# A change to a kernel

A Trainium2 kernel in raw Bass. Each change is traced through the code before it is run; then its result is given, and at the end why.

## The inputs

The reference program's inputs, by name, type and shape:

~~~text
x: float32 [64, 32, 256]
itok_B_1_198: int32 [64]
itok_B_0_7: int32 [64]
itok_B_0_6: int32 [64]
itok_B_0_15: int32 [64]
L0_cond_weights: float32 [200, 32, 32]
L0_attn_Wq: float32 [2048, 256]
L0_attn_Wk: float32 [2048, 256]
L0_attn_Wv: float32 [2048, 256]
L0_attn_Wg: float32 [2048, 256]
L0_attn_Wo: float32 [256, 2048]
L0_attn_Ws1: float32 [16, 256]
L0_attn_Ws2: float32 [1024, 16]
L0_attn_bs2: float32 [1024]
L0_attn_g_norm_weight: float32 [128]
L0_cond2_Wg: float32 [256, 1024]
L0_cond2_Wu: float32 [256, 1024]
L0_cond2_Wd: float32 [1024, 256]
L0_cond2_Ag: float32 [8, 256, 16]
L0_cond2_Bg: float32 [8, 16, 1024]
L0_cond2_Au: float32 [8, 256, 16]
L0_cond2_Bu: float32 [8, 16, 1024]
L0_cond2_Ad: float32 [8, 1024, 16]
L0_cond2_Bd: float32 [8, 16, 256]
L0_ffn_w1: float32 [682, 256]
L0_ffn_w3: float32 [682, 256]
L0_ffn_w2: float32 [256, 682]
L1_cond_W: float32 [256, 256]
L1_cond_A: float32 [8, 16, 256]
L1_cond_Bm: float32 [8, 256, 16]
L1_cond_scalings: float32 [8]
L1_attn_W_qkv: float32 [256, 768]
L1_attn_b_qkv: float32 [768]
L1_attn_W_dense: float32 [256, 256]
L1_attn_b_dense: float32 [256]
L1_cond2_W: float32 [16, 256, 256]
L1_cond2_b: float32 [16, 256]
L1_ffn_w_gate_up: float32 [1408, 256]
L1_ffn_w_down: float32 [256, 704]
~~~

## The kernel

This version passes the check below. Parts that the changes do not touch are left out, as marked.

~~~python
from contextlib import ExitStack
import concourse.bass as bass
from concourse import mybir
from concourse.bass import ds
F32 = mybir.dt.float32
F32R = mybir.dt.float32r
BF16 = mybir.dt.bfloat16
I32 = mybir.dt.int32
ALU = mybir.AluOpType
ACT = mybir.ActivationFunctionType
AX = mybir.AxisListType
P = 128
B, T, D = 64, 32, 256
BPG = P // T
G = B // BPG
KD = D // P
H0, DK, M0 = 16, 128, 64
HQ = 4
NQ = H0 // HQ
QW = HQ * DK
SW = HQ * M0
RS = 16
STEPS = NQ * G
SLICE = KD * 4 * QW // G
RING = 4
LEAD = G + 1
CLAMP = 32.0
RMS_EPS = 1e-5
def attention0(nc, k, xres, x, cond, wcond, w_slices, wo, ws1, ws2b, gnorm, rope_cos, rope_sin, maskA, mask01):
    with ExitStack() as ctx:
        sb, psum, sem = k.tools(ctx)
        ident = k.ident
        hsT = sb("hsT", [P, KD, G * P])
        uT = sb("uT", [RS + 1, G * P])
        w_raw = sb("w_raw", [P, RING, SLICE])
        w_hi = sb("w_hi", [P, 2, KD * 4 * QW], F32R)
        w_lo = sb("w_lo", [P, 2, KD * 4 * QW], F32R)
        w_o = sb("w_o", [P, H0, D])
        w_s1 = sb("w_s1", [P, KD, RS])
        w_s2 = sb("w_s2", [RS + 1, H0 * M0])
        gn_col = sb("gn_col", [P, 1])
        cosb = sb("cosb", [P, QW])
        sinb = sb("sinb", [P, QW])
        mA = sb("mA", [P, QW])
        m01 = sb("m01", [P, QW])
        idx = sb("idx", [1, B], I32)
        xg = [sb(f"xg{i}", [P, D]) for i in range(2)]
        bd = [sb(f"bd{i}", [P, P]) for i in range(2)]
        hs_hi = sb("hs_hi", [P, KD, P], F32R)
        hs_lo = sb("hs_lo", [P, KD, P], F32R)
        u_st = sb("u_st", [RS + 1, P])
        tq = [sb(f"tq{i}", [P, QW]) for i in range(2)]
        tk = [sb(f"tk{i}", [P, QW]) for i in range(2)]
        q_r = sb("q_r", [P, QW])
        k_r = sb("k_r", [P, QW])
        qT_s = sb("qT_s", [P, QW])
        kT_s = sb("kT_s", [P, QW])
        v_s = sb("v_s", [P, 2, QW])
        th = sb("th", [P, QW])
        gs = sb("gs", [P, 2, QW])
        sclip = sb("sclip", [P, SW])
        es = sb("es", [P, SW])
        enz = sb("enz", [P, SW])
        esT_s = sb("esT_s", [P, SW])
        am = sb("am", [P, QW])
        ok = sb("ok", [P, SW])
        oksh = sb("oksh", [P, SW])
        ex = sb("ex", [P, SW])
        exz = sb("exz", [P, SW])
        pr = sb("pr", [P, SW])
        mx = sb("mx", [P, HQ])
        sm = sb("sm", [P, HQ])
        rsm = sb("rsm", [P, HQ])
        pT_s = sb("pT_s", [P, SW])
        w2m = sb("w2m", [P, QW])
        sq = sb("sq", [P, QW])
        ms = sb("ms", [P, HQ])
        mse = sb("mse", [P, HQ])
        mhalf = sb("mhalf", [P, HQ])
        rstd = sb("rstd", [P, HQ])
        og1 = sb("og1", [P, QW])
        og = sb("og", [P, QW])
        ogT_s = sb("ogT_s", [P, QW])
        PJ = [psum(f"PJ{i}", [P, QW]) for i in range(2)]
        TA = psum("TA", [P, QW])
        TB = psum("TB", [P, QW])
        AW = psum("AW", [P, QW])
        SC = psum("SC", [P, QW])
        OE = psum("OE", [P, QW])
        OO = psum("OO", [P, QW])
        def heads(ap, n=HQ):
            return ap.rearrange("p (h d) -> p h d", h=n)
        def halves(ap):
            return ap.rearrange("p (h s d) -> p h s d", h=HQ, s=2)
        def pairs(ap):
            return ap.rearrange("p (a e d) -> p a e d", a=HQ // 2, e=2)
        ld = sem("ld")
        xg_in = [sem(f"xg_in{i}") for i in range(2)]
        bd_in = [sem(f"bd_in{i}") for i in range(2)]
        bd_zero = sem("bd_zero")
        u_ones = sem("u_ones")
        hsT_mm = sem("hsT_mm")
        hsT_ev = sem("hsT_ev")
        uT_mm = sem("uT_mm")
        uT_ev = sem("uT_ev")
        consts = sem("consts")
        wo_scaled = sem("wo_scaled")
        w_in = [sem(f"w_in{r}") for r in range(RING)]
        hs_first, u_copied, hs_second = sem("hs_first"), sem("u_copied"), sem("hs_second")
        w_next = sem("w_next")
        w_first, w_second, w_lead = sem("w_first"), sem("w_second"), sem("w_lead")
        early = sem("early")
        q_mm, k_mm, v_mm, g_mm = sem("q_mm"), sem("k_mm"), sem("v_mm"), sem("g_mm")
        s_mm, cum_mm = sem("s_mm"), sem("cum_mm")
        q_rot, k_rot = sem("q_rot"), sem("k_rot")
        q_add, k_add = sem("q_add"), sem("k_add")
        qT_tr, kT_tr, esT_tr, pT_tr, ogT_tr = [sem(n) for n in ("qT_tr", "kT_tr", "esT_tr", "pT_tr", "ogT_tr")]
        qT_ev, kT_ev, esT_ev, pT_ev, ogT_ev = [sem(n) for n in ("qT_ev", "kT_ev", "esT_ev", "pT_ev", "ogT_ev")]
        v_ev = sem("v_ev")
        s_clip, s_exp, z_rec = sem("s_clip"), sem("s_exp"), sem("z_rec")
        a_mm, a_mask = sem("a_mm"), sem("a_mask")
        ok_mm, ok_z, ok_max, ok_sub, ok_exp = [sem(n) for n in ("ok_mm", "ok_z", "ok_max", "ok_sub", "ok_exp")]
        p_sum, p_rec, p_z, p_norm = sem("p_sum"), sem("p_rec"), sem("p_z"), sem("p_norm")
        w2_mm, w2_mask = sem("w2_mm"), sem("w2_mask")
        o_mm, o_sq, o_ms, o_eps, o_rstd, o_gate, o_norm = [
            sem(n) for n in ("o_mm", "o_sq", "o_ms", "o_eps", "o_rstd", "o_gate", "o_norm")]
        g_tanh, g_silu = sem("g_tanh"), sem("g_silu")
        y_mm, y_add = sem("y_mm"), sem("y_add")
        block = ctx.enter_context(nc.Block())
        def load_xw(eng, i, e):
            g = i * 2 + e
            if not isinstance(i, int):
                eng.wait_ge(hsT_mm, g - 1)
            eng.dma_start(xg[e][:, :], x[ds(g * P, P), :]).then_inc(xg_in[e], 16)
            for b in range(BPG):
                w = eng.value_load(idx[0:1, ds(g * BPG + b, 1)], min_val=0, max_val=wcond.shape[0] - 1)
                blk = bd[e][b * T:(b + 1) * T, b * T:(b + 1) * T]
                eng.dma_start(blk, wcond[ds(w, 1), :, :].rearrange("a c d -> (a c) d")).then_inc(bd_in[e], 16)
        LOADS = 8
        @block.sync
        def _(sp):
            sp.dma_start(idx[:, :], cond.unsqueeze(0)).then_inc(early, 16)
            sp.dma_start(w_s1[:, :, :], ws1).then_inc(early, 16)
            sp.wait_ge(early, 32)
            sp.wait_ge(bd_zero, 2)
            load_xw(sp, 0, 0)
            load_xw(sp, 0, 1)
            with sp.Fori(1, G // 2) as i:
                load_xw(sp, i, 0)
                load_xw(sp, i, 1)
            for to, of in ((w_s2, ws2b), (cosb, rope_cos), (sinb, rope_sin), (mA, maskA), (m01, mask01), (gn_col, gnorm)):
                sp.dma_start(to[:, :], of).then_inc(ld, 16)
            sp.dma_start(w_o[:, :, :], wo).then_inc(ld, 16)
            sp.dma_start(xres[:, :, :], x.rearrange("(g p) d -> p g d", p=P)).then_inc(ld, 16)
            for n in range(LEAD):
                if n >= RING:
                    sp.wait_ge(w_lead, n - RING + 1)
                sp.dma_start(w_raw[:, n % RING, :], w_slices[n, :, :]).then_inc(w_in[n % RING], 16)
            def load_slice(n, landed, split):
                sp.wait_ge(w_next, landed)
                sp.wait_ge(w_second, split)
                sp.dma_start(w_raw[:, n % RING, :], w_slices[ds(n, 1), :, :].rearrange("a p n -> (a p) n")).then_inc(w_next, 16)
            sp.wait_ge(w_lead, G - 1)
            sp.wait_ge(w_second, 1)
            sp.dma_start(w_raw[:, LEAD % RING, :], w_slices[LEAD, :, :]).then_inc(w_next, 16)
            load_slice(LEAD + 1, 16, 1)
            with sp.Fori(LEAD + 2, STEPS) as n:
                load_slice(n, sp.snap((n - LEAD) * 16), sp.snap(n - RING - G + 2))
        @block.gpsimd
        def _(pool):
            for i in range(2):
                pool.memset(bd[i][:, :], 0.0).then_inc(bd_zero, 1)
            pool.memset(uT[:, :], 1.0).then_inc(u_ones, 1)
            pool.memset(mhalf[:, :], -0.5).then_inc(consts, 1)
            pool.wait_ge(consts, 1)
            pool.wait_ge(ld, 16 * LOADS)
            pool.tensor_scalar(w_o[:, :, :], w_o[:, :, :], gn_col[:, 0:1], 0.5, ALU.mult, ALU.mult).then_inc(wo_scaled, 1)
            def split(n):
                slot, cols = n // G % 2, ds(n % G * SLICE, SLICE)
                pool.wait_ge(w_first, n + 1)
                pool.tensor_tensor(w_lo[:, slot, cols], w_raw[:, n % RING, :], w_hi[:, slot, cols].bitcast(F32),
                                   ALU.subtract).then_inc(w_second, 1)
            def rotate_q(i):
                pool.wait_ge(q_rot, i + 1)
                pool.wait_ge(qT_tr, i)
                pool.tensor_tensor(q_r[:, :], tq[0][:, :], tq[1][:, :], ALU.add).then_inc(q_add, 1)
            def rotate_k(i):
                pool.wait_ge(k_rot, i + 1)
                pool.wait_ge(kT_tr, i)
                pool.tensor_tensor(k_r[:, :], tk[0][:, :], tk[1][:, :], ALU.add).then_inc(k_add, 1)
            def norm(i):
                pool.wait_ge(o_eps, i + 1)
                pool.tensor_tensor(rstd[:, :], mse[:, :], mhalf[:, :], ALU.pow).then_inc(o_rstd, 1)
                pool.wait_ge(o_rstd, i + 1)
                pool.wait_ge(o_gate, i + 1)
                pool.wait_ge(ogT_tr, i)
                pool.tensor_tensor(heads(og[:, :]), heads(og1[:, :]),
                                   rstd[:, :].unsqueeze(2).to_broadcast([P, HQ, DK]), ALU.mult).then_inc(o_norm, 1)
            def step(i, nxt, more):
                if nxt:
                    rotate_q(i + 1)
                pool.wait_ge(ok_exp, i + 1)
                pool.tensor_tensor(exz[:, :], ex[:, :], enz[:, :], ALU.mult).then_inc(p_z, 1)
                if nxt:
                    rotate_k(i + 1)
                if more:
                    split(i + LEAD)
                norm(i)
            split(G - 1)
            split(G)
            rotate_q(0)
            rotate_k(0)
            step(0, True, True)
            with pool.Fori(1, STEPS - LEAD) as i:
                step(i, True, True)
            with pool.Fori(STEPS - LEAD, STEPS - 1) as i:
                step(i, True, False)
            step(STEPS - 1, False, False)
        @block.tensor
        def _(pe):
            def hs_group(i, e):
                g = i * 2 + e
                pe.wait_ge(xg_in[e], 16 * (i + 1))
                pe.wait_ge(bd_in[e], 64 * (i + 1))
                if not isinstance(i, int):
                    pe.wait_ge(hsT_ev, g - 1)
                for c in range(KD):
                    m = pe.matmul(PJ[e][:, c * P:(c + 1) * P], xg[e][:, c * P:(c + 1) * P], bd[e][:, :],
                                  start=True, stop=True)
                m.then_inc(hsT_mm, 1)
            hs_group(0, 0)
            hs_group(0, 1)
            with pe.Fori(1, G // 2) as i:
                hs_group(i, 0)
                hs_group(i, 1)
            pe.wait_ge(hsT_ev, G)
            pe.wait_ge(early, 32)
            for n in range(4):
                for c in range(KD):
                    m = pe.matmul([TA, TB, AW, SC][n][0:RS, :], w_s1[:, c, :], hsT[:, c, n * 512:(n + 1) * 512],
                                  start=(c == 0), stop=(c == KD - 1))
                m.then_inc(uT_mm, 1)
            def project(i, n, bank, done):
                slot = i // G % 2
                terms = [(h, w, c) for c in range(KD) for h, w in ((hs_hi, w_hi), (hs_lo, w_hi), (hs_hi, w_lo))]
                for j, (h, w, c) in enumerate(terms):
                    m = pe.matmul(bank[:, :], h[:, c, :], w[:, slot, (c * 4 + n) * QW:(c * 4 + n + 1) * QW],
                                  start=(j == 0), stop=(j == len(terms) - 1))
                m.then_inc(done, 1)
            def proj_q(i):
                pe.wait_ge(hs_second, i + 1)
                pe.wait_ge(w_second, i // G * G + 1)
                pe.wait_ge(v_ev, i)
                project(i, 0, PJ[0], q_mm)
            def proj_k(i):
                pe.wait_ge(g_silu, i)
                project(i, 1, PJ[1], k_mm)
            def proj_v(i):
                pe.wait_ge(q_rot, i + 1)
                project(i, 2, PJ[0], v_mm)
            def slots(i):
                pe.wait_ge(u_copied, i + 1)
                pe.wait_ge(z_rec, i)
                pe.matmul(SC[:, 0:SW], u_st[:, :], w_s2[:, ds(i // G * SW, SW)], start=True, stop=True).then_inc(s_mm, 1)
            def proj_g(i):
                pe.wait_ge(k_rot, i + 1)
                project(i, 3, PJ[1], g_mm)
            def running(i):
                pe.wait_ge(s_exp, i + 1)
                pe.matmul(SC[:, SW:2 * SW], m01[:, 0:P], es[:, :], start=True, stop=True).then_inc(cum_mm, 1)
            def turn(bank, src, n, done):
                for h in range(n):
                    m = pe.transpose(bank[:, h * P:(h + 1) * P], src[:, h * P:(h + 1) * P], ident[:, :])
                m.then_inc(done, 1)
            def step(i, nxt, prev):
                pe.wait_ge(q_add, i + 1)
                pe.wait_ge(pT_ev, i)
                turn(TA, q_r, HQ, qT_tr)
                pe.wait_ge(k_add, i + 1)
                pe.wait_ge(w2_mask, i)
                turn(TB, k_r, HQ, kT_tr)
                if nxt:
                    proj_q(i + 1)
                pe.wait_ge(s_exp, i + 1)
                pe.wait_ge(y_add, i - 1) if prev else None
                for h in range(SW // P):
                    m = pe.transpose(OE[:, SW + h * P:SW + (h + 1) * P], es[:, h * P:(h + 1) * P], ident[:, :])
                m.then_inc(esT_tr, 1)
                pe.wait_ge(qT_ev, i + 1)
                pe.wait_ge(kT_ev, i + 1)
                for h in range(HQ):
                    hp = slice(h * P, (h + 1) * P)
                    m = pe.matmul(AW[:, hp], kT_s[:, hp], qT_s[:, hp], start=True, stop=True)
                m.then_inc(a_mm, 1)
                if nxt:
                    proj_k(i + 1)
                if prev:
                    pe.wait_ge(o_norm, i)
                    turn(TB, og, HQ, ogT_tr)
                pe.wait_ge(a_mask, i + 1)
                pe.wait_ge(esT_ev, i + 1)
                for h in range(HQ):
                    m = pe.matmul(OE[:, h * M0:(h + 1) * M0], am[:, h * P:(h + 1) * P], es[:, h * M0:(h + 1) * M0],
                                  start=True, stop=True)
                m.then_inc(ok_mm, 1)
                if nxt:
                    proj_v(i + 1)
                    slots(i + 1)
                if prev:
                    heads_out(i - 1, i + 1)
                if nxt:
                    running(i + 1)
                pe.wait_ge(p_norm, i + 1)
                for h in range(SW // P):
                    m = pe.transpose(TA[:, h * P:(h + 1) * P], pr[:, h * P:(h + 1) * P], ident[:, :])
                m.then_inc(pT_tr, 1)
                pe.wait_ge(pT_ev, i + 1)
                pe.wait_ge(esT_ev, i + 1)
                pe.wait_ge(ogT_ev, i)
                for h in range(HQ):
                    rows, col = slice(h % 2 * M0, (h % 2 + 1) * M0), slice(h // 2 * P, (h // 2 + 1) * P)
                    m = pe.matmul([AW, TB][h % 2][:, col], esT_s[rows, col], pT_s[rows, col], start=True, stop=True)
                m.then_inc(w2_mm, 1)
                if nxt:
                    proj_g(i + 1)
                pe.wait_ge(w2_mask, i + 1)
                pe.wait_ge(v_ev, i + 1)
                for h in range(HQ):
                    m = pe.matmul(OO[:, h * P:(h + 1) * P], w2m[:, h * P:(h + 1) * P], v_s[:, i % 2, h * P:(h + 1) * P],
                                  start=True, stop=True)
                m.then_inc(o_mm, 1)
            def heads_out(i, oks):
                pe.wait_ge(ogT_ev, i + 1)
                pe.wait_ge(ok_z, oks)
                pe.wait_ge(wo_scaled, 1)
                for h in range(HQ):
                    m = pe.matmul(OE[:, 0:D], ogT_s[:, h * P:(h + 1) * P], w_o[:, ds(i // G * HQ + h, 1), :],
                                  start=(h == 0), stop=(h == HQ - 1))
                m.then_inc(y_mm, 1)
            pe.wait_ge(ld, 16 * LOADS)
            proj_q(0)
            proj_k(0)
            proj_v(0)
            slots(0)
            proj_g(0)
            running(0)
            step(0, True, False)
            step(1, True, True)
            with pe.Fori(2, STEPS - 1) as i:
                step(i, True, True)
            step(STEPS - 1, False, True)
            pe.wait_ge(o_norm, STEPS)
            turn(TB, og, HQ, ogT_tr)
            heads_out(STEPS - 1, STEPS)
        @block.scalar
        def _(act):
            def copy(out_, in_, ready, n, done):
                act.wait_ge(ready, n)
                act.activation(out_, in_, ACT.Copy).then_inc(done, 1)
            def v_out(i):
                copy(v_s[:, i % 2, :], PJ[0][:, :], v_mm, i + 1, v_ev)
            def s_e(i):
                act.wait_ge(s_clip, i + 1)
                act.activation(es[:, :], sclip[:, :], ACT.Exp).then_inc(s_exp, 1)
            def g_t(i):
                act.wait_ge(g_mm, i + 1)
                act.wait_ge(g_silu, i)
                act.activation(th[:, :], PJ[1][:, :], ACT.Tanh, scale=0.5).then_inc(g_tanh, 1)
            def stationaries(i):
                g = i % G
                if not isinstance(i, int) or i > 0:
                    act.wait_ge(g_mm, i)
                    act.wait_ge(hs_second, i)
                act.activation(hs_hi[:, :, :], hsT[:, :, ds(g * P, P)], ACT.Copy).then_inc(hs_first, 1)
                act.activation(u_st[:, :], uT[:, ds(g * P, P)], ACT.Copy).then_inc(u_copied, 1)
            def split(n):
                slot, cols = n // G % 2, ds(n % G * SLICE, SLICE)
                act.activation(w_hi[:, slot, cols], w_raw[:, n % RING, :], ACT.Copy).then_inc(w_first, 1)
            def step(i, nxt, prev, more=False, far=True):
                copy(qT_s[:, :], TA[:, :], qT_tr, i + 1, qT_ev)
                copy(kT_s[:, :], TB[:, :], kT_tr, i + 1, kT_ev)
                copy(esT_s[:, :], OE[:, SW:2 * SW], esT_tr, i + 1, esT_ev)
                if more:
                    act.wait_ge(g_mm, i + 1)
                    act.wait_ge(w_next, 16 * (i + 1))
                    split(i + LEAD)
                if prev:
                    copy(ogT_s[:, :], TB[:, :], ogT_tr, i, ogT_ev)
# ... lines 389 to 400 left out
                act.activation(sq[:, :], OO[:, :], ACT.Square).then_inc(o_sq, 1)
            for n in range(LEAD):
                act.wait_ge(w_in[n % RING], 16 * (n // RING + 1))
                split(n)
            act.wait_ge(hsT_ev, G)
            act.wait_ge(uT_ev, 4)
# ... lines 407 to 411 left out
            step(0, True, False, True)
            with act.Fori(1, STEPS - LEAD) as i:
                step(i, True, True, True)
            with act.Fori(STEPS - LEAD, STEPS - 2) as i:
                step(i, True, True)
            step(STEPS - 2, True, True, False, False)
            step(STEPS - 1, False, True)
            copy(ogT_s[:, :], TB[:, :], ogT_tr, STEPS, ogT_ev)
        @block.vector
        def _(dve):
            def hs_out(i, e):
                g = i * 2 + e
                dve.wait_ge(hsT_mm, g + 1)
                dve.tensor_copy(hsT[:, :, ds(g * P, P)], PJ[e][:, 0:D].rearrange("p (c r) -> p c r", c=KD)).then_inc(hsT_ev, 1)
            with dve.Fori(0, G // 2) as i:
                hs_out(i, 0)
                hs_out(i, 1)
# ... lines 429 to 432 left out
            for n in range(G - 1):
                dve.wait_ge(w_first, n + 1)
                dve.tensor_tensor(w_lo[:, 0, n * SLICE:(n + 1) * SLICE], w_raw[:, n % RING, :],
                                  w_hi[:, 0, n * SLICE:(n + 1) * SLICE].bitcast(F32), ALU.subtract).then_inc(w_lead, 1)
            dve.wait_ge(ld, 16 * LOADS)
            def hs_rest(i):
                dve.wait_ge(hs_first, i + 1)
                dve.tensor_tensor(hs_lo[:, :, :], hsT[:, :, ds(i % G * P, P)], hs_hi[:, :, :].bitcast(F32),
                                  ALU.subtract).then_inc(hs_second, 1)
            def rope(i, bank, ready, t, added, done):
                dve.wait_ge(ready, i + 1)
                if not isinstance(i, int) or i > 0:
                    dve.wait_ge(added, i)
                dve.tensor_tensor(t[0][:, :], bank[:, :], cosb[:, :], ALU.mult)
                dve.tensor_tensor(halves(t[1][:, :]), halves(bank[:, :])[:, :, ::-1, :], halves(sinb[:, :]),
                                  ALU.mult).then_inc(done, 1)
            def clip(i):
                dve.wait_ge(s_mm, i + 1)
                dve.tensor_scalar(sclip[:, :], SC[:, 0:SW], CLAMP, -CLAMP, ALU.min, ALU.max).then_inc(s_clip, 1)
            def z(i):
                dve.wait_ge(cum_mm, i + 1)
                dve.reciprocal(enz[:, :], SC[:, SW:2 * SW]).then_inc(z_rec, 1)
            def silu(i):
                dve.wait_ge(g_tanh, i + 1)
                dve.scalar_tensor_tensor(out=gs[:, i % 2, :], in0=th[:, :], scalar=1.0, in1=PJ[1][:, :],
                                         op0=ALU.add, op1=ALU.mult).then_inc(g_silu, 1)
            def per_head(ap):
                return ap[:, :].unsqueeze(2).to_broadcast([P, HQ, M0])
            def y_out(i):
                dve.wait_ge(y_mm, i + 1)
                xr = xres[:, ds(i % G, 1), :].rearrange("p a d -> p (a d)")
                dve.tensor_tensor(xr, OE[:, 0:D], xr, ALU.add).then_inc(y_add, 1)
# ... lines 465 to 517 left out
            step(0, True, False)
            with dve.Fori(1, STEPS - 2) as i:
                step(i, True, True)
            step(STEPS - 2, True, True, False)
            step(STEPS - 1, False, True)
            y_out(STEPS - 1)
def mlp0(nc, k, xres, idx, wg, wu, wd, ag, au, ad, bg, bu, bd, w1, w3, w2):
    F = wg.shape[2]
    FC = F // P
    W = 512
    RG = W // P
    NS = B * T // W
    BS = W // T
    H = w1.shape[2]
    HC = -(-H // P)
# ... lines 533 to 535 left out
    with ExitStack() as ctx:
# ... lines 537 to 558 left out
        (ld, nrm, ones_set, idx_cast, hot_set, x_copy, xT_tr, xT_ev, u_mm, u_mask, gate_mm, up_mm, tanh, t_mul, h_mul,
         dn_mm, ad_mm, ad_mask, z_mm, z_ev, x_add) = [sem("m0_" + n) for n in (
            "ld nrm ones_set idx_cast hot_set x_copy xT_tr xT_ev u_mm u_mask gate_mm up_mm tanh t_mul h_mul "
            "dn_mm ad_mm ad_mask z_mm z_ev x_add").split()]
        tern_abs, tern_sum, tern_scl, tern_hi, tern_done = [sem("m0_" + n) for n in (
            "tern_abs tern_sum tern_scl tern_hi tern_done").split()]
        h1_mm, h3_mm, f_tanh, f_t, f_h, f_dn = [sem("m0_" + n) for n in "h1_mm h3_mm f_tanh f_t f_h f_dn".split()]
        block = ctx.enter_context(nc.Block())
        loads = [(w1_s, w1), (w3_s, w3), (w2_s[:, 0:full, :], w2[0:full * P, :].rearrange("(c p) d -> p c d", p=P)),
# ... lines 568 to 570 left out
        def _(sp):
            sp.dma_start(idx_i[:, :], idx.partition_broadcast(P)).then_inc(ld, 16)
            for to, of in loads:
                sp.dma_start(to if isinstance(to, bass.AP) else to[tuple([slice(None)] * len(of.shape))], of).then_inc(ld, 16)
        LD = 16 * (1 + len(loads))
        @block.gpsimd
        def _(pool):
            pool.memset(ones[:, :], 1.0).then_inc(ones_set, 1)
            pool.memset(sums[:, :], 0.0).then_inc(ones_set, 1)
        @block.tensor
        def _(pe):
            pe.wait_ge(ld, LD)
            pe.wait_ge(ones_set, 2)
            pe.wait_ge(tern_abs, 1)
            pe.matmul(bank[7][:, 0:4], ones[:, :], sums[:, :], start=True, stop=True).then_inc(tern_sum, 1)
            pe.wait_ge(tern_done, 1)
            with pe.Fori(0, NS) as i:
                pe.wait_ge(x_copy, i + 1)
                for c in range(KD):
                    for r in range(RG):
                        m = pe.transpose(bank[c][:, r * P:(r + 1) * P], x_st[:, r, c * P:(c + 1) * P], k.ident[:, :])
                m.then_inc(xT_tr, 1)
                pe.wait_ge(xT_ev, i + 1)
                for n, a in enumerate((ag_s, au_s)):
                    for c in range(KD):
                        m = pe.matmul(bank[2 + n][:, :], a[:, c, :], xT[:, c, :], start=(c == 0), stop=(c == KD - 1))
                m.then_inc(u_mm, 1)
                pe.wait_ge(u_mask, i + 1)
                def down(m):
                    pe.wait_ge(h_mul, i * FC + m + 1)
                    for c in range(KD):
                        pe.matmul(bank[4 + c][:, :], wd_s[:, m, c * P:(c + 1) * P], hT[:, m % 2, :],
                                  start=(m == 0), stop=False)
                    q = pe.matmul(bank[6][:, :], ad_s[:, m, :], hT[:, m % 2, :], start=(m == 0), stop=(m == FC - 1))
                    q.then_inc(dn_mm, 1)
                for m in range(FC):
                    cols = slice(m * P, (m + 1) * P)
                    if m >= 2:
                        pe.wait_ge(h_mul, i * FC + m - 1)
                    for n, (w, bb, u, done) in enumerate(((wg_s, bg_s, ugm, gate_mm), (wu_s, bu_s, uum, up_mm))):
                        for c in range(KD):
                            pe.matmul(bank[2 * n + m % 2][:, :], w[:, c, cols], xT[:, c, :], start=(c == 0), stop=False)
                        pe.matmul(bank[2 * n + m % 2][:, :], bb[:, cols], u[:, :], start=False, stop=True).then_inc(done, 1)
                    if m >= 1:
                        down(m - 1)
                down(FC - 1)
                pe.wait_ge(ad_mask, i + 1)
                for c in range(KD):
                    m = pe.matmul(bank[4 + c][:, :], bd_s[:, c * P:(c + 1) * P], adm[:, :], start=False, stop=True)
                m.then_inc(z_mm, 1)
                pe.wait_ge(z_ev, 2 * (i + 1))
                def fdown(m):
                    pe.wait_ge(f_h, i * HC + m + 1)
                    for r in range(RG):
                        q = pe.matmul(bank[4 + r][:, 0:D], hT[0:hw[m], m % 2, r * P:(r + 1) * P], hi2[0:hw[m], m, :],
                                      start=(m == 0), stop=(m == HC - 1))
                    q.then_inc(f_dn, 1)
                for m in range(HC):
                    cols = slice(m * P, m * P + hw[m])
                    if m >= 2:
                        pe.wait_ge(f_h, i * HC + m - 1)
                    for n, (w, done) in enumerate(((hi1, h1_mm), (hi3, h3_mm))):
                        for c in range(KD):
                            q = pe.matmul(bank[2 * n + m % 2][0:hw[m], :], w[:, c, cols], zT[:, c, :],
                                          start=(c == 0), stop=(c == KD - 1))
                        q.then_inc(done, 1)
                    if m >= 1:
                        fdown(m - 1)
                fdown(HC - 1)
        @block.scalar
        def _(act):
            with act.Fori(0, NS) as i:
                act.wait_ge(x_copy, i + 1)
                act.wait_ge(xT_tr, i + 1)
                for c in range(KD):
                    m = act.activation(xT[:, c, :], bank[c][:, :], ACT.Copy)
                m.then_inc(xT_ev, 1)
                for m in range(FC):
                    act.wait_ge(gate_mm, i * FC + m + 1)
                    act.activation(th[:, m % 2, :], bank[m % 2][:, :], ACT.Tanh, scale=0.5).then_inc(tanh, 1)
                act.wait_ge(z_mm, i + 1)
                for c in range(KD):
                    act.activation(zT[:, c, :], bank[4 + c][:, :], ACT.Copy, scale=0.5).then_inc(z_ev, 1)
                for m in range(HC):
                    act.wait_ge(h1_mm, i * HC + m + 1)
                    act.activation(th[0:hw[m], m % 2, :], bank[m % 2][0:hw[m], :], ACT.Tanh,
                                   scale=scl[0:hw[m], 6:7]).then_inc(f_tanh, 1)
        @block.vector
        def _(dve):
# ... lines 660 to 670 left out
            def link(ins):
                ins.then_inc(nrm, 1)
                n[0] += 1
                dve.wait_ge(nrm, n[0])
# ... lines 675 to 689 left out
            def spread(i):
                return hot[:, ds(i * BS, BS)].unsqueeze(2).to_broadcast([P, BS, T])
            def rows(ap):
                return ap.rearrange("p (b t) -> p b t", t=T)
            with dve.Fori(0, NS) as i:
                dve.tensor_copy(x_st[:, :, :], xres[:, ds(i * RG, RG), :]).then_inc(x_copy, 1)
                dve.wait_ge(u_mm, i + 1)
# ... lines 697 to 725 left out
def attention1(nc, k, xres, idx, wc, aa, bm, scal, wqkv, bqkv, wden, bden, cneg, rcos, rsin):
    HD, NH = 16, 16
    NB4 = 4
    with ExitStack() as ctx:
# ... lines 730 to 746 left out
        S = psum("S3", [P, 4, 4, P])
        A = psum("A3", [P, 512])
        QK = psum("QK3", [P, 512])
        KT = psum("KT3", [P, 512])
        O = psum("O3", [P, 512])
        (ld, ones_set, idx_cast, hot_eq, hot_set, x_copy, xT_tr, xT_ev, a_mm, a_mask, c_mm, cT_ev, qk_mm, v_mm, qk_add,
         v_add, r_cos, r_sin, r_sum, qT_tr, kT_tr, qT_ev, kT_ev, s_mm, s_cut, s_max, s_sub, s_exp, s_sum, s_rec, e_tr,
         o_mm, o_nrm, oT_tr, oT_ev, y_mm, y_add, pads) = [sem("a1_" + n) for n in (
            "ld ones_set idx_cast hot_eq hot_set x_copy xT_tr xT_ev a_mm a_mask c_mm cT_ev qk_mm v_mm qk_add "
            "v_add r_cos r_sin r_sum qT_tr kT_tr qT_ev kT_ev s_mm s_cut s_max s_sub s_exp s_sum s_rec e_tr "
            "o_mm o_nrm oT_tr oT_ev y_mm y_add pads").split()]
        loads = [(wc_s, wc), (aa_s, aa), (bm_s, bm), (wqkv_s, wqkv), (wden_s, wden), (scal_s, scal), (cneg_s, cneg),
                 (rcos_s, rcos), (rsin_s, rsin)]
        LD = 16 * (3 + len(loads))
        block = ctx.enter_context(nc.Block())
        @block.sync
        def _(sp):
            sp.dma_start(idx_i[:, :], idx.partition_broadcast(P)).then_inc(ld, 16)
            sp.dma_start(bqkv_s[:, :], bqkv.partition_broadcast(P)).then_inc(ld, 16)
            sp.dma_start(bden_s[:, :], bden.unsqueeze(0)).then_inc(ld, 16)
            for to, of in loads:
                sp.dma_start(to[tuple([slice(None)] * len(of.shape))], of).then_inc(ld, 16)
        @block.gpsimd
        def _(pool):
            pool.memset(ones[:, :], 1.0).then_inc(ones_set, 1)
            pool.memset(qk[:, :, :], 0.0).then_inc(pads, 1)
            pool.memset(eT[:, :, :], 0.0).then_inc(pads, 1)
            pool.wait_ge(ld, LD)
            def front(g):
                pool.wait_ge(qk_add, g + 1)
                rot = qk[:, :, 0:4]
                swapped = rot.rearrange("p h (s d) -> p h s d", s=2)[:, :, ::-1, :]
                cos = rcos_s[:, :].unsqueeze(1).to_broadcast([P, 2 * NH, 4])
                sin = rsin_s[:, :].rearrange("p (s d) -> p s d", s=2).unsqueeze(1).to_broadcast([P, 2 * NH, 2, 2])
                pool.tensor_tensor(r1[:, :, :], rot, cos, ALU.mult).then_inc(r_cos, 1)
                pool.tensor_tensor(r2[:, :, :].rearrange("p h (s d) -> p h s d", s=2), swapped, sin, ALU.mult).then_inc(r_sin, 1)
                pool.wait_ge(r_cos, g + 1)
                pool.wait_ge(r_sin, g + 1)
                pool.tensor_tensor(rot, r1[:, :, :], r2[:, :, :], ALU.add).then_inc(r_sum, 1)
            with pool.Fori(0, G) as g:
                front(g)
        @block.tensor
        def _(pe):
# ... lines 790 to 816 left out
            def turn_qk(g):
                pe.wait_ge(r_sum, g + 1)
                for n, (bank, done) in enumerate(((QK, qT_tr), (KT, kT_tr))):
                    if n == 1:
                        pe.wait_ge(kT_ev, g)
                    for a in range(4):
                        src = qk[:, n * NH + 4 * a:n * NH + 4 * a + 4, :].rearrange("p h d -> p (h d)")
                        m = pe.transpose(bank[:, a * P:(a + 1) * P], src, k.ident[:, :])
                    m.then_inc(done, 1)
            def scores(g):
                pe.wait_ge(qT_ev, g + 1)
                pe.wait_ge(kT_ev, g + 1)
                pe.wait_ge(s_cut, g)
                for a in range(4):
                    for b in range(4):
                        rows = slice(32 * b, 32 * b + HD)
                        m = pe.matmul(S[:, b, a, :], qT[rows, a, :], kT[rows, a, :], start=True, stop=True,
                                      tile_position=(32 * b, 0))
                m.then_inc(s_mm, 1)
# ... lines 836 to 852 left out
            def step(g):
                front(g + 1)
                turn_qk(g + 1)
                scores(g + 1)
                back(g)
# ... lines 858 to 860 left out
            step(0)
            with pe.Fori(1, G - 1) as g:
                step(g)
            back(G - 1)
        @block.scalar
        def _(act):
            def front(g):
                act.activation(x_st[:, :], xres[:, ds(g, 1), :].rearrange("p a d -> p (a d)"), ACT.Copy).then_inc(x_copy, 1)
                act.wait_ge(xT_tr, g + 1)
                act.activation(xT[:, :, :].rearrange("p c r -> p (c r)"), A[:, 0:D], ACT.Copy).then_inc(xT_ev, 1)
                act.wait_ge(c_mm, g + 1)
                act.activation(cT[:, :, :].rearrange("p c r -> p (c r)"), A[:, 0:D], ACT.Copy).then_inc(cT_ev, 1)
                for t_, bank, tr, ev in ((qT, QK, qT_tr, qT_ev), (kT, KT, kT_tr, kT_ev)):
                    act.wait_ge(tr, g + 1)
                    act.wait_ge(s_mm, g)
                    act.activation(t_[:, :, :].rearrange("p c r -> p (c r)"), bank[:, :], ACT.Copy).then_inc(ev, 1)
            def soft(g):
                act.wait_ge(s_sub, g + 1)
                act.activation(ex[:, :, :], sh[:, :, :], ACT.Exp, scale=HD ** -0.5).then_inc(s_exp, 1)
            def back(g):
                act.wait_ge(oT_tr, g + 1)
                act.activation(oT[:, :, :].rearrange("p c r -> p (c r)"), O[:, 0:D], ACT.Copy).then_inc(oT_ev, 1)
            front(0)
            with act.Fori(0, G - 1) as g:
                soft(g)
                front(g + 1)
                back(g)
            soft(G - 1)
            back(G - 1)
        @block.vector
        def _(dve):
# ... lines 892 to 897 left out
            def heads(ap):
                return ap.rearrange("p (h d) -> p h d", d=HD)
            def front(g):
                dve.wait_ge(a_mm, g + 1)
                dve.tensor_tensor(am_[:, :].rearrange("p (b t) -> p b t", t=T), A[:, 0:P].rearrange("p (b t) -> p b t", t=T),
                                  hot[:, ds(g * BPG, BPG)].unsqueeze(2).to_broadcast([P, BPG, T]), ALU.mult).then_inc(a_mask, 1)
            def front2(g):
                dve.wait_ge(qk_mm, g + 1)
                dve.tensor_tensor(qk[:, :, 0:HD], heads(QK[:, :]), heads(bqkv_s[:, 0:2 * D]), ALU.add).then_inc(qk_add, 1)
                dve.wait_ge(v_mm, g + 1)
                dve.tensor_tensor(v[:, g % 2, :], A[:, 0:D], bqkv_s[:, 2 * D:3 * D], ALU.add).then_inc(v_add, 1)
            def cut(g):
                dve.wait_ge(s_mm, g + 1)
                for b in range(BPG):
                    q = slice(b * T, (b + 1) * T)
                    m = dve.tensor_tensor(s[q, :, :], S[q, :, :, q].rearrange("p b a j -> p (b a) j"),
                                          cneg_s[q, :].unsqueeze(1).to_broadcast([T, NH, T]), ALU.add)
                m.then_inc(s_cut, 1)
            def soft(g):
                dve.wait_ge(s_cut, g + 1)
                dve.tensor_reduce(mx[:, :], s[:, :, :], AX.X, ALU.max).then_inc(s_max, 1)
                dve.wait_ge(s_max, g + 1)
                dve.tensor_tensor(sh[:, :, :], s[:, :, :], mx[:, :].unsqueeze(2).to_broadcast([P, NH, T]),
                                  ALU.subtract).then_inc(s_sub, 1)
            def soft2(g):
                dve.wait_ge(s_exp, g + 1)
                for b in range(BPG):
                    q = slice(b * T, (b + 1) * T)
                    m = dve.transpose(eT[q, :, q], ex[q, :, :])
                m.then_inc(e_tr, 1)
                dve.tensor_reduce(sm[:, :], ex[:, :, :], AX.X, ALU.add).then_inc(s_sum, 1)
                dve.wait_ge(s_sum, g + 1)
                dve.reciprocal(rs[:, :].rearrange("p (a b) -> p b a", b=4), sm[:, :].rearrange("p (b a) -> p b a", b=4)).then_inc(s_rec, 1)
            def back(g):
                dve.wait_ge(o_mm, g + 1)
                dve.wait_ge(s_rec, g + 1)
                dve.tensor_tensor(heads(o[:, :]), heads(O[:, 0:D]), rs[:, :].unsqueeze(2).to_broadcast([P, NH, HD]),
                                  ALU.mult).then_inc(o_nrm, 1)
                dve.wait_ge(y_mm, g + 1)
                xr = xres[:, ds(g, 1), :].rearrange("p a d -> p (a d)")
                dve.tensor_tensor(xr, O[:, 0:D], xr, ALU.add).then_inc(y_add, 1)
# ... lines 939 to 941 left out
            soft(0)
            with dve.Fori(0, G - 1) as g:
                front(g + 1)
                soft2(g)
# ... lines 946 to 951 left out
def mlp1(nc, k, xres, out, idx, we, be, w1, w2):
    NE = be.shape[0]
# ... lines 954 to 956 left out
    HC = -(-I1 // P)
    hw = [min(P, I1 - m * P) for m in range(HC)]
    QMAX, QEPS = 127.0, 1e-8
    RND = 12582912.0
    with ExitStack() as ctx:
# ... lines 962 to 983 left out
        XT, Y, YT, GU, HT, DN = (psum("XT4", [P, 512]), psum("Y4", [P, 512]), psum("YT4", [P, 1024], BF16),
                                 psum("GU4", [P, 1536]), psum("HT4", [P, 1024], BF16), psum("DN4", [P, 512]))
        (ld, wq_abs, wq_scale, wq_rec, wq_eps, wq_rnd, wq_clip, wq_int, wq_tr, wq_ev, dg_set, dg_mm, dg_ev, ones_set, z_set, idx_cast,
         hot_set, hot_copy, x_copy, xT_tr, xT_ev, y_mm, y_ev, y_abs, y_sc, y_rec, y_rnd, y_clip, y_int, y_tr, yT_ev, gu_mm,
         gu_ev, sxh, g_tanh, g_t, h_mul, h_abs, sxx, h_sc, h_sc2, h_sc3, h_rec, h_rs, h_rnd, h_clip, h_int, h_tr, hT_ev, d_mm, d_ev, x_add, st) = [
            sem("m1_" + n) for n in (
            "ld wq_abs wq_scale wq_rec wq_eps wq_rnd wq_clip wq_int wq_tr wq_ev dg_set dg_mm dg_ev ones_set z_set idx_cast "
            "hot_set hot_copy x_copy xT_tr xT_ev y_mm y_ev y_abs y_sc y_rec y_rnd y_clip y_int y_tr yT_ev gu_mm "
            "gu_ev sxh g_tanh g_t h_mul h_abs sxx h_sc h_sc2 h_sc3 h_rec h_rs h_rnd h_clip h_int h_tr hT_ev d_mm d_ev x_add st").split()]
        st2 = [st, sem("m1_st_odd")]
        loads = [(w1_s[:, :, :], w1.rearrange("(c p) d -> p c d", p=P)), (w2_s[:, :, :], w2.rearrange("(c p) d -> p c d", p=P)),
                 (be_s[:, :], be), (we_s[:, :, :, :], we)]
        LD = 16 * (1 + len(loads))
        NT = R1 * KD + R2 * HC
        NDG = R1 + R2
# ... lines 999 to 1004 left out
        def _(sp):
            sp.dma_start(idx_i[:, :], idx.partition_broadcast(NE)).then_inc(ld, 16)
            for to, of in loads:
                sp.dma_start(to, of).then_inc(ld, 16)
            def store(i, e):
                sp.wait_ge(x_add, i * 2 + e + 1)
                sp.dma_start(out[ds((i * 2 + e) * P, P), :], xo[:, e, :]).then_inc(st2[e], 16)
            with sp.Fori(0, G // 2) as i:
                store(i, 0)
                store(i, 1)
            for e in range(2):
                sp.wait_ge(st2[e], 16 * (G // 2))
        @block.gpsimd
        def _(pool):
            pool.memset(ones[:, :], 1.0).then_inc(ones_set, 1)
            pool.memset(xTm[:, :, :, :], 0.0).then_inc(z_set, 1)
            pool.tensor_copy(idb[:, :], k.ident[:, :]).then_inc(ones_set, 1)
            pool.wait_ge(hot_set, 1)
            def stationary(g):
                pool.wait_ge(y_mm, g)
                pool.tensor_copy(hot_st[:, :, :], hot[:, ds(g * BPG, BPG)].unsqueeze(2).to_broadcast([NE, BPG, T])).then_inc(hot_copy, 1)
            stationary(0)
            with pool.Fori(1, G) as g:
                stationary(g)
        @block.tensor
        def _(pe):
# ... lines 1031 to 1059 left out
            def gate_up(g):
                pe.wait_ge(y_int, g + 1)
                for c in range(KD):
                    m = pe.transpose(YT[:, c * P:(c + 1) * P], yq[:, c * P:(c + 1) * P], idb[:, :])
                m.then_inc(y_tr, 1)
                pe.wait_ge(yT_ev, g + 1)
                pe.wait_ge(gu_ev, g)
                for n in range(0, R1 * P, 512):
                    cols = slice(n, min(n + 512, R1 * P))
                    for c in range(KD):
                        m = pe.matmul(GU[:, cols], yqT[:, c, :], w1qT[:, c, cols], start=(c == 0), stop=(c == KD - 1))
                m.then_inc(gu_mm, 1)
            def back(g):
                pe.wait_ge(h_int, g + 1)
                for m in range(HC):
                    q = pe.transpose(HT[0:hw[m], m * P:(m + 1) * P], hq[:, m * P:m * P + hw[m]], idb[:, :])
                q.then_inc(h_tr, 1)
                pe.wait_ge(hT_ev, g + 1)
                pe.wait_ge(d_ev, g)
                for m in range(HC):
                    q = pe.matmul(DN[:, 0:D], hqT[0:hw[m], m, :], w2qT[0:hw[m], m, :], start=(m == 0), stop=(m == HC - 1))
                q.then_inc(d_mm, 1)
            front(0)
            gate_up(0)
            def step(g):
                front(g + 1)
                back(g)
                gate_up(g + 1)
            step(0)
            with pe.Fori(1, G - 1) as g:
                step(g)
            back(G - 1)
        @block.scalar
        def _(act):
            act.wait_ge(wq_clip, 1)
            act.activation(w1q[:, :, :], w1_s[:, :, :], ACT.Copy, bias=-RND).then_inc(wq_int, 1)
            act.wait_ge(wq_clip, 2)
            act.activation(w2q[:, :, :], w2_s[:, :, :], ACT.Copy, bias=-RND).then_inc(wq_int, 1)
            for n, (src, dst, w) in enumerate(wT):
                act.wait_ge(wq_tr, n + 1)
                act.activation(dst, [YT, HT][n % 2][0:w, 0:P], ACT.Copy).then_inc(wq_ev, 1)
            act.wait_ge(z_set, 1)
            def front(g):
                act.wait_ge(xT_tr, g)
                act.activation(x_st[:, :], xres[:, ds(g, 1), :].rearrange("p a d -> p (a d)"), ACT.Copy).then_inc(x_copy, 1)
                act.wait_ge(xT_tr, g + 1)
                act.wait_ge(y_mm, g)
                for b in range(BPG):
                    cols = slice(b * T, (b + 1) * T)
                    m = act.activation(xTm[:, b, :, cols], XT[:, 0:D].rearrange("p (c r) -> p c r", c=KD)[:, :, cols], ACT.Copy)
                m.then_inc(xT_ev, 1)
            def mid(g):
                act.wait_ge(y_clip, g + 1)
                act.activation(yq[:, :], y_s[:, g % 2, :], ACT.Copy, bias=-RND).then_inc(y_int, 1)
                act.wait_ge(y_tr, g + 1)
                act.activation(yqT[:, :, :].rearrange("p c r -> p (c r)"), YT[:, 0:D], ACT.Copy).then_inc(yT_ev, 1)
            def hid(g):
                act.wait_ge(gu_ev, g + 1)
                act.wait_ge(sxh, g + 1)
                act.activation(th[:, :], gu[:, 0:I1], ACT.Tanh, scale=row[:, g % 2, 3:4]).then_inc(g_tanh, 1)
            def back(g):
                act.wait_ge(h_clip, g + 1)
                act.activation(hq[:, :], hr[:, :], ACT.Copy, bias=-RND).then_inc(h_int, 1)
                act.wait_ge(h_tr, g + 1)
                act.activation(hqT[:, 0:HC - 1, :].rearrange("p c r -> p (c r)"), HT[:, 0:(HC - 1) * P], ACT.Copy)
                act.activation(hqT[0:hw[-1], HC - 1, :], HT[0:hw[-1], (HC - 1) * P:HC * P], ACT.Copy).then_inc(hT_ev, 1)
            front(0)
            mid(0)
            hid(0)
            with act.Fori(0, G - 1) as g:
                front(g + 1)
                back(g)
                mid(g + 1)
                hid(g + 1)
            back(G - 1)
        @block.vector
        def _(dve):
# ... lines 1137 to 1179 left out
            def mid(g):
                dve.wait_ge(gu_mm, g + 1)
                dve.tensor_tensor(gu[:, :], GU[:, 0:R1 * P], sw1[:, :], ALU.mult).then_inc(gu_ev, 1)
# ... lines 1183 to 1203 left out
            def back(g, e, i):
                dve.wait_ge(d_mm, g + 1)
                dve.wait_ge(st2[e], 16 * i)
                dve.scalar_tensor_tensor(out=xo[:, e, :], in0=DN[:, 0:D], scalar=row[:, e, 6:7], in1=sw2[:, :],
                                         op0=ALU.mult, op1=ALU.mult).then_inc(d_ev, 1)
                dve.wait_ge(d_ev, g + 1)
                xr = xres[:, ds(g, 1), :].rearrange("p a d -> p (a d)")
                dve.tensor_tensor(xo[:, e, :], xo[:, e, :], xr, ALU.add).then_inc(x_add, 1)
# ... lines 1212 to 1214 left out
            def step(g, e, i):
                front(g + 1)
                back(g, e, i)
                mid(g + 1)
                hid(g + 1)
            step(0, 0, 0)
            step(1, 1, 0)
            with dve.Fori(1, G // 2 - 1) as i:
                step(i * 2, 0, i)
                step(i * 2 + 1, 1, i)
# ... lines 1225 to 1228 left out
def build(nc, a, out, stages=('a0', 'm0', 'a1', 'm1')):
    with ExitStack() as whole:
        made = []
        def tools(ctx):
            def sb(name, shape, dt=F32):
                return ctx.enter_context(nc.sbuf_tensor(name, shape, dt))
            def psum(name, shape, dt=F32):
                return ctx.enter_context(nc.psum_tensor(name, shape, dt))
            def sem(name):
                made.append(nc.alloc_semaphore(name=name))
                return made[-1]
            return sb, psum, sem
# ... lines 1241 to 1247 left out
        first = sem("first")
        with nc.Block() as block:
            @block.sync
            def _(sp):
                sp.dma_start(k.ident[:, :], a["identity"]).then_inc(first, 16)
                sp.dma_start(k.pcol[:, :], a["pcol"]).then_inc(first, 16)
                sp.dma_start(k.prow[:, :], a["prow"]).then_inc(first, 16)
                sp.wait_ge(first, 48)
                if 'xin' in a:
                    sp.dma_start(xres[:, :, :], a["xin"].rearrange("(g p) d -> p g d", p=P)).then_inc(first, 16)
                    sp.wait_ge(first, 64)
# ... lines 1259 to 1264 left out
        if 'm1' not in stages:
            fin = sem("fin")
            with nc.Block() as block:
                @block.sync
                def _(sp):
                    sp.dma_start(out.rearrange("(g p) d -> p g d", p=P), xres[:, :, :]).then_inc(fin, 16)
                    sp.wait_ge(fin, 16)
ATT0 = "x cond wcond w_slices wo ws1 ws2b gnorm rope_cos rope_sin mask_scale mask01".split()
MLP0 = "ada0 wg wu wd ag au ad bg bu bd w1 w3 w2".split()
ATT1 = "ada1 wc aa bm scal wqkv1 bqkv1 wden bden cneg rcos1 rsin1".split()
MLP1 = "expert we be w1i w2i".split()
def layout(i):
    import numpy as np
    def rows(a, n=P):
        return a.reshape(a.shape[0] // n, n, a.shape[1]).transpose(1, 0, 2)
    def ranks(a):
        return rows(a.transpose(1, 0, 2).reshape(a.shape[1], P))
    w = np.stack([rows(i["L0_attn_W" + c].T).reshape(P, KD, NQ, QW) for c in "qkvg"], 3)
    slices = w.transpose(2, 0, 1, 3, 4).reshape(NQ, P, G, SLICE).transpose(0, 2, 1, 3).reshape(STEPS, P, SLICE)
    NH1 = 16
    by_part = np.arange(3 * D).reshape(NH1, 3, D // NH1).transpose(1, 0, 2).ravel()
    return {
        "x": i["x"].reshape(B * T, D), "cond": i["itok_B_1_198"], "wcond": i["L0_cond_weights"],
        "w_slices": slices,
        "wo": rows(i["L0_attn_Wo"].T), "ws1": rows(i["L0_attn_Ws1"].T),
        "ws2b": np.concatenate([i["L0_attn_Ws2"].T, i["L0_attn_bs2"][None]], 0),
# ... lines 1291 to 1305 left out
def constants():
    import numpy as np
    def rotary(width):
        inv = 1.0 / np.float32(10000.0) ** (np.arange(0, width, 2, dtype=np.float32) / width)
        angle = np.arange(T, dtype=np.float32)[:, None] * inv[None].astype(np.float32)
        c, s = np.cos(angle), np.sin(angle)
        return np.tile(np.concatenate([c, c], 1), (BPG, 1)), np.tile(np.concatenate([-s, s], 1), (BPG, 1))
# ... lines 1313 to 1317 left out
    return {
        "identity": np.eye(P, dtype=np.float32),
        "pcol": (np.arange(P) // 16).astype(np.float32).reshape(P, 1), "prow": np.arange(P, dtype=np.float32).reshape(P, 1),
        "rope_cos": np.tile(cos0, (1, HQ)), "rope_sin": np.tile(sin0, (1, HQ)),
        "mask_scale": np.tile(seen * np.float32(DK ** -0.5), (1, HQ)), "mask01": np.tile(seen, (1, HQ)),
        "cneg": np.tile(later, (BPG, 1)), "rcos1": cos1, "rsin1": sin1,
    }
def kernel(**inputs):
# ... lines 1326 to 1330 left out
    for name, a in {**layout({n: np.asarray(v) for n, v in inputs.items()}), **constants()}.items():
        a = np.ascontiguousarray(a)
        arrays[f"in_{name}"] = a
        aps[name] = nc.dram_tensor(f"in_{name}", a.shape, mybir.dt.from_np(a.dtype), kind="ExternalInput").ap()
    out = nc.dram_tensor("out_rows", (B * T, D), F32, kind="ExternalOutput").ap()
# ... lines 1336 to 1339 left out
~~~

## The check

Each version is built for the chip and then run in the instruction-level simulator with its race detector on. The run must end, and the outputs must be finite and agree with the reference within bounds. A version can fail by a data race, a semaphore race, a deadlock, NaN or inf, wrong values, a read of memory that it has not written, or a refusal by the build. The simulator fills memory that was never written with NaN and refuses most reads of bytes that still belong to an earlier tile.

## Change 1, to the kernel above

~~~diff
--- before.py
+++ after.py
@@ -156,16 +156,9 @@
                 if n >= RING:
                     sp.wait_ge(w_lead, n - RING + 1)
                 sp.dma_start(w_raw[:, n % RING, :], w_slices[n, :, :]).then_inc(w_in[n % RING], 16)
-            def load_slice(n, landed, split):
-                sp.wait_ge(w_next, landed)
-                sp.wait_ge(w_second, split)
+            with sp.Fori(LEAD, STEPS) as n:
+                sp.wait_ge(w_second, n - G + 1)
                 sp.dma_start(w_raw[:, n % RING, :], w_slices[ds(n, 1), :, :].rearrange("a p n -> (a p) n")).then_inc(w_next, 16)
-            sp.wait_ge(w_lead, G - 1)
-            sp.wait_ge(w_second, 1)
-            sp.dma_start(w_raw[:, LEAD % RING, :], w_slices[LEAD, :, :]).then_inc(w_next, 16)
-            load_slice(LEAD + 1, 16, 1)
-            with sp.Fori(LEAD + 2, STEPS) as n:
-                load_slice(n, sp.snap((n - LEAD) * 16), sp.snap(n - RING - G + 2))
         @block.gpsimd
         def _(pool):
             for i in range(2):
~~~

### Trace

1. The diff has one hunk, on the sync queue of `attention0`. It removes `load_slice`, the two unrolled loads (slices 17 and 18) and the waits on `w_next`, `w_lead` and `w_second`. It adds one loop `Fori(LEAD, STEPS)` with the single wait `w_second >= n - G + 1`. Touched: `w_raw[:, n % RING, :]`, `w_next`, `w_second`, `w_lead`.

2. Constants: BPG = 4, G = 16, LEAD = 17, RING = 4, NQ = 4, STEPS = 64. The loop runs n = 17..63, which is 47 DMAs, each `.then_inc(w_next, 16)`. The waits are `w_second >= 2` for n = 17 (slot 1), 3 for n = 18 (slot 2), 25 for n = 40 (slot 0) and 48 for n = 63 (slot 3).

3. Waits that go with the removed block: `w_lead >= 15`, `w_second >= 1`, per slice `w_next >= (n - 17) * 16`, and `w_second >= n - 18`.

4. Who increments `w_second`: only the pool's `split(n)`. It runs `split(15)`, `split(16)`, then `split(i + 17)` in steps 0..46. So `w_second = k` after pool split of slice 14 + k, with a final value of 2 + 47 = 49. The new wait n - 15 means that the pool split of slice n - 1 is complete. The old wait n - 18 meant slice n - 4.

5. Can a new wait hang? For n = 17 it needs pool `split(16)`, which waits `w_first >= 17`. The scalar engine reaches that in `for n in range(LEAD)`, from the `w_in` loads issued before the loop. For n = 18 it needs pool `split(17)` in pool step 0, which waits `w_first >= 18`. That comes from the scalar step 0, behind `g_mm >= 1` and `w_next >= 16`, and DMA 17 supplies the latter. Each DMA n depends only on slice n - 1 and on step n - 18. The scalar engine needs DMA n in step n - 17. Pool step n - 18 reaches its split after `ok_exp >= n - 17` and `k_rot >= n - 16`, which it also had to pass in the passing order, and scalar step n - 17 comes after scalar step n - 18. The largest wait, 48, is below 49. No cycle shows in the printed lines.

6. Can two DMAs on `w_next` be in flight together? The Trainium skill, DMA: Bandwidth & Descriptors, warns that a shared semaphore can then reach its count early. DMA n is issued after pool `split(n - 1)`, which waits `w_first >= n`. That is incremented by scalar `split(n - 1)`, issued after `act.wait_ge(w_next, 16 * (i + 1))` with i = n - 18. For n = 18 this is 16, for n = 40 it is 368, for n = 63 it is 736, each equal to the removed `(n - LEAD) * 16`. Only DMAs 17..n - 1 have been issued by then, so the count means all have landed. The removed `w_next` wait is implied through scalar, pool and sync, and the scalar wait at each value has one possible source.

7. Can DMA n overwrite the slot while slice n - 4 is still read, for n >= 19? The readers of slice n - 4 >= 15 are scalar `split` and pool `split`. Pool `split(n - 4)` has completed, since `w_second` counts at least n - 15 > n - 18 from one source. The scalar read is covered by `w_first >= n`, which the pool waited for. Closed by the new wait itself.

8. The first two trips differ: slot 1 holds slice 13 and slot 2 holds slice 14. Their second reader is the vector engine, `for n in range(G - 1): dve.tensor_tensor(w_lo..., w_raw[:, n % RING, :], ...).then_inc(w_lead, 1)`. The slice 13 read ends at `w_lead = 14`, the slice 14 read at 15. The last surviving sync wait is `w_lead >= n - RING + 1` for n = 16, which is 13 and covers slices 0..12 only.

9. Does `w_second >= 2` imply `w_lead >= 14`? Before `split(16)` the pool waits on `consts`, `ld`, `w_first >= 16` and `w_first >= 17`. The scalar lead loop waits only on `w_in`: slice 16 needs `w_in[0] >= 80`, whose DMA followed `w_lead >= 13`. So the chain carries vector progress only up to slice 12. The scalar waits on `hsT_ev` and `uT_ev` come after that loop. Nothing orders the vector read of slice 13 in `w_raw[:, 1, :]` against DMA 17's write to the same bytes.

10. For n = 18, pool `split(17)` follows `rotate_q(0)`, which waits `q_rot >= 1`. The vector engine increments that in `rope`, later in its stream than the lead loop, so this trip has a chain through the vector queue. The calls lie in left-out vector lines and are not guessed at.

11. Shapes, engines and memory use are unchanged. The wait value is now an unsnapped register expression, of the same form as `pool.wait_ge(w_first, n + 1)`.

12. Weighing: no hang, and the `w_next` sharing is closed by step 6. The pair in step 9 is unordered on every schedule. In time the vector read will probably finish first, because two scalar and pool splits and a DMA stand in between, so wrong values are unlikely. The race detector should still report DMA 17's write to slot 1 against the vector read of slice 13, once guarded by `sp.wait_ge(w_lead, G - 1)`. The forecast is a data race.

Verdict before the run: it fails with a data race (chance of passing: 7 in 100).

### Result

The version failed with a data race.

~~~text
RaceCondition: Single-core race (core 0)
WRITE(w_raw) without proper synchronization with prior op READ(w_raw) which is DVE instruction #34, but this WRITE is only synchronized with DVE instructions through #33. The current op is SDMA packets on HWDGE queue of SP (qSPDynamicHW) engines 0,1,2,3,4,5,6,7,8,9,10,11,12,13,14,15 (#110 on engine 0).
Prior Instruction I-1450 : DVE TensorTensor wait:S[w_first]>=14 out=[dt.float32r@w_lo_set+3328:[[8192, 128], [1, 256]]] in=[dt.float32@w_raw_set+256:[[1024, 128], [1, 256]], dt.float32@w_hi_set+3328:[[8192, 128], [1, 256]]] op=AluOpType.subtract  update:S[w_lead]++1
Current Instruction I-436 :  SP DMACopy out=[dt.float32@w_raw_set:R[SP_tmp_430][[1024, 128], [1, 256]], R64[SP_bcreg0_lo:SP_bcreg0_hi]] in=[dt.float32@in_w_slices_set:R[SP_tmp_434][[256, 128], [1, 256]], R64[SP_bcreg0_lo:SP_bcreg0_hi]] queue=qSPDynamicHW mode=Copy oob_is_err=True cce_op=AluOpType.bypass single_packet=False ant_dge_precooked=True  update:S[w_next]+=16
~~~

## Trying a fix

Step 9 found this. DVE #34 is slice 13's subtract (w_lo+3328 = 13 * 256, w_raw+256 = slot 1); the write, ordered through DVE #33 only, is SP's looped DMA. A repair needs w_lead >= 14 before trip 17; the removed `sp.wait_ge(w_lead, G - 1)` supplies 15.

~~~diff
--- before.py
+++ after.py
@@ -157,4 +157,5 @@
                     sp.wait_ge(w_lead, n - RING + 1)
                 sp.dma_start(w_raw[:, n % RING, :], w_slices[n, :, :]).then_inc(w_in[n % RING], 16)
+            sp.wait_ge(w_lead, G - 1)
             with sp.Fori(LEAD, STEPS) as n:
                 sp.wait_ge(w_second, n - G + 1)
~~~

All 15 vector reads end before DMA 17, which covers slots 1 and 2; later trips overwrite slices read only by scalar and pool, ordered by `w_second`. The vector lead loop needs only slices already loaded, so the wait adds no cycle. The remaining risk is a complaint about `w_next`, but each later increment follows the scalar wait for the earlier count. A pass is likely. Chance of passing: 92 in 100.

The patched version passed the check.

The pass confirms that the restored wait orders the vector reads before the loop; the patched version was not run on a chip. The patch cures the fault and keeps the new loop. It gives up one overlap: slice 17's DMA, which needs 14, also waits for slice 14's read. The forecast's "needs only slices already loaded" is too narrow: the vector queue first passes `dve.wait_ge(hsT_mm, g + 1)`, and the slices need only be issued. Left-out lines 429 to 432 also stand before the vector lead loop, so the printed code alone does not show that the wait adds no cycle; the original version, which passes, has the same wait at the same place.

## Why change 1 failed

The rule comes from the code: a `w_raw` slot may be refilled only after both readers of its old slice have finished. Before the change, `sp.wait_ge(w_lead, G - 1)` protected slots 1 and 2.

The Trainium skill, Trainium Architecture — The Big Picture, says that engines synchronise only through semaphores, so the pair is unordered on a chip too. A late vector read would corrupt `w_lo`. Timing likely hides it (not run).

The trace in hindsight. Steps 8 and 9 decided it, and they hold. They named the vector read of slice 13 in slot 1 and showed that the chain behind `w_second >= 2` carries only `w_lead >= 13`.

Step 10 rested on left-out vector lines for the call of `rope`. The runs do not test it: the first one stopped at slot 1, and in the second the restored wait of 15 covers slice 14 as well. Step 12's remark that the vector read "will probably finish first" was a guess, not run.

The patched version keeps the new loop without a `w_next` wait on the sync queue. In the simulator this bears out steps 5 to 7: no hang, no semaphore race on `w_next`, and no slot overwrite from n = 19 on.

To carry over. When unrolled lead-in loads of a ring buffer are folded into the steady loop, find who reads each slot's old contents on the first trips. If another engine and semaphore served the lead-in, compute the highest count of that semaphore which the surviving waits still imply.
